# Start-up reordering: split of the up-condition rows into bf16 parts, bank choice for the first transposes and last up group, load queues, and row-sum placement

A Trainium2 kernel in raw Bass, reviewed for correctness before it was run.

## The reference

~~~python
import numpy as np
import jax
import jax.numpy as jnp
def _softmax(x, axis=-1):
    return jax.nn.softmax(x, axis=axis)
def _gelu(x):
    return jax.nn.gelu(x, approximate=True)
def _silu(x):
    return jax.nn.silu(x)
def _sigmoid(x):
    return jax.nn.sigmoid(x)
def _layernorm(x, axis=-1, eps=1e-05):
    m = jnp.mean(x, axis=axis, keepdims=True)
    v = jnp.var(x, axis=axis, keepdims=True)
    return (x - m) / jnp.sqrt(v + eps)
def _scatter_add(tgt, idx, src, axis=0):
    return tgt.at[idx].add(src)
def _segment_sum(src, seg, n):
    return jax.ops.segment_sum(src, seg, n)
kernel_name = 'mk_cond_resid_d1_seqx_r4_3925ba'
def setup_inputs(seed: int=0):
    np.random.seed(seed)
    _w = jnp.asarray
    def _rec_inputs():
        import jax
        import jax.numpy as jnp
        _rk = jax.random.key(seed)
        x = -0.000125 + 0.9999 * jax.random.normal(jax.random.fold_in(_rk, 1), (64, 64, 256), jnp.float32)
        _lenS = 64 - jax.random.randint(jax.random.fold_in(_rk, 7), (64,), 0, max(1, 64 // 4) + 1, jnp.int32)
        _lenS2 = 64 - jax.random.randint(jax.random.fold_in(_rk, 8), (64,), 0, max(1, 64 // 4) + 1, jnp.int32)
        cond_512 = 0.0061147 + 1.02565 * jax.random.normal(jax.random.fold_in(_rk, 11), (64, 128), jnp.float32)
        return (x, cond_512)
    x, cond_512 = _rec_inputs()
    def _L0_cond_setup():
        import jax, jax.numpy as jnp
        import numpy as np
        B, S, D, H, C = (8, 1024, 256, 64, 128)
        INIT_RANGE = 0.01
        key = jax.random.key(seed)
        ks = jax.random.split(key, 6)
        return {'hidden_states': jax.random.normal(ks[0], (B, S, D), dtype=jnp.float32), 'conditions': jax.random.normal(ks[1], (B, C), dtype=jnp.float32), 'down_project': jax.random.normal(ks[2], (D, H), dtype=jnp.float32) * INIT_RANGE, 'down_gamma': jax.random.normal(ks[3], (C, H), dtype=jnp.float32), 'down_beta': jnp.zeros((C, H), dtype=jnp.float32), 'up_project': jax.random.normal(ks[4], (H, D), dtype=jnp.float32) * INIT_RANGE, 'up_gamma': jax.random.normal(ks[5], (C, D), dtype=jnp.float32), 'up_beta': jnp.zeros((C, D), dtype=jnp.float32)}
    _L0_cond_all = _L0_cond_setup()
    _L0_cond_in = {k: v for k, v in _L0_cond_all.items() if k in ('down_project', 'down_gamma', 'down_beta', 'up_project', 'up_gamma', 'up_beta')}
    del _L0_cond_all
    return {'x': x, 'cond_512': cond_512, 'L0_cond_down_project': _L0_cond_in['down_project'], 'L0_cond_down_gamma': _L0_cond_in['down_gamma'], 'L0_cond_down_beta': _L0_cond_in['down_beta'], 'L0_cond_up_project': _L0_cond_in['up_project'], 'L0_cond_up_gamma': _L0_cond_in['up_gamma'], 'L0_cond_up_beta': _L0_cond_in['up_beta']}
def reference(x, cond_512, L0_cond_down_project, L0_cond_down_gamma, L0_cond_down_beta, L0_cond_up_project, L0_cond_up_gamma, L0_cond_up_beta):
    import jax
    import jax.numpy as jnp
    def _L0_cond_ref(hidden_states, conditions, down_project, down_gamma, down_beta, up_project, up_gamma, up_beta):
        import jax, jax.numpy as jnp
        import numpy as np
        B, S, D, H, C = (8, 1024, 256, 64, 128)
        INIT_RANGE = 0.01
        dg = conditions @ down_gamma
        db = conditions @ down_beta
        ug = conditions @ up_gamma
        ub = conditions @ up_beta
        w_down = down_project[None, :, :] * dg[:, None, :] + db[:, None, :]
        down = jnp.einsum('bsd,bdh->bsh', hidden_states, w_down)
        act = jax.nn.relu(down)
        w_up = up_project[None, :, :] * ug[:, None, :] + ub[:, None, :]
        up = jnp.einsum('bsh,bhd->bsd', act, w_up)
        return up + hidden_states
    x = x + _L0_cond_ref(x, cond_512, L0_cond_down_project, L0_cond_down_gamma, L0_cond_down_beta, L0_cond_up_project, L0_cond_up_gamma, L0_cond_up_beta)
    return x
_drawn_inputs = setup_inputs
def setup_inputs(seed=0):
    import zlib
    import numpy as np
    out = dict(_drawn_inputs(seed))
    spreads = {'L0_cond_down_beta': (0.0, 0.1), 'L0_cond_up_beta': (0.0, 0.1)}
    factors = {'L0_cond_down_project': 2.7, 'L0_cond_down_gamma': 2.726, 'L0_cond_up_gamma': 2.7}
    for name, (base, spread) in spreads.items():
        noise = np.random.default_rng([zlib.crc32(name.encode()), seed]).standard_normal(out[name].shape)
        drawn = base * np.exp(spread * noise) if base else spread * noise
        out[name] = jnp.asarray(drawn.astype(out[name].dtype))
    for name, factor in factors.items():
        out[name] = (out[name] * factor).astype(out[name].dtype)
    return out
~~~

## The kernel before

This version passed the check below.

~~~python
from contextlib import ExitStack
import concourse.bass as bass
from concourse import mybir
F32 = mybir.dt.float32
BF16 = mybir.dt.bfloat16
ALU = mybir.AluOpType
ACT = mybir.ActivationFunctionType
P = 128
B, S, D = 64, 64, 256
H, C = 64, 128
J = P // S
NQ = B // J
T = 4
NG = NQ // T
DC = D // P
NT = T * S
PARTS = 3
BH = B // 2
QH = NQ // 2
ACT_SLOTS = 4
W_SLOTS = 4
DVE_SUMS = 2
LAST_PIECES = ((0, 2), (2, 1), (3, 1))
WARM = (4, 2)
def adapter_kernel(nc, x, cond, down_project, down_gamma, down_beta,
                   up_project, up_gamma, up_beta, out):
    x_groups = x.rearrange("(g i j) s d -> g (j s) i d", i=T, j=J)
    out_groups = out.rearrange("(g i j) s d -> g (j s) i d", i=T, j=J)
    with ExitStack() as ctx:
        def sbuf(name, shape, dt=F32):
            return ctx.enter_context(nc.sbuf_tensor(name, shape, dt))
        def bank(name, dt=F32):
            return ctx.enter_context(nc.psum_tensor(name, [P, 512], dt))
        def sem(name):
            return ctx.enter_context(nc.semaphore(name))
        x_sb = sbuf("x_sb", [P, NG, T, D])
        out_sb = sbuf("out_sb", [P, NG, T, D])
        cond_sb = sbuf("cond_sb", [B, C])
        up_cond = sbuf("up_cond", [C, 2, D])
        down_cond = sbuf("down_cond", [C, 2, J, H])
        dp_sb = sbuf("dp_sb", [P, DC, H])
        up_sb = sbuf("up_sb", [P, 2, D])
        ident = sbuf("ident", [P, P])
        fold = sbuf("fold", [P, S])
        same_half = sbuf("same_half", [P, J, H])
        onehot = sbuf("onehot", [PARTS * BH, BH], BF16)
        spread = sbuf("spread", [PARTS * BH, BH, H], BF16)
        condT = sbuf("condT", [C, B])
        condT4 = sbuf("condT4", [C, PARTS + 1, BH])
        parts = sbuf("parts", [P, 2 * D], BF16)
        later_parts = sbuf("later_parts", [PARTS * BH, 2 * D], BF16)
        middle = sbuf("middle", [P, 2 * D], BF16)
        low = sbuf("low", [P, 2 * D], BF16)
        rest = sbuf("rest", [P, 2 * D])
        coef = sbuf("coef", [P, NG, 2, T])
        xT = sbuf("xT", [P, 2, DC, T, J, S])
        row_sum = sbuf("row_sum", [P, NG, T])
        sum_diag = sbuf("sum_diag", [P, 2, T, S])
        scaled = sbuf("scaled", [P, 2, 2, T, S])
        down_sum = sbuf("down_sum", [P, 2, T, S])
        act = sbuf("act", [P, ACT_SLOTS, T, P])
        w_mul = sbuf("w_mul", [P, W_SLOTS, 2 * D])
        w_add = sbuf("w_add", [P, W_SLOTS, 2 * D])
        w_up = sbuf("w_up", [P, NQ, D])
        xT_ps = [bank(f"xT_ps{c}") for c in range(DC)]
        down_ps = [bank(f"down_ps{n}") for n in range(2)]
        up_ps = [bank(f"up_ps{n}") for n in range(T // 2)]
        ug_ps = bank("ug_ps")
        ub_ps = bank("ub_ps")
        x_in = [sem(f"x_in{g}") for g in range(NG)]
        cond_in = sem("cond_in")
        up_cond_in = sem("up_cond_in")
        down_cond_in = sem("down_cond_in")
        dp_in = sem("dp_in")
        up_in = sem("up_in")
        out_done = sem("out_done")
        zeroed = sem("zeroed")
        ident_ready = sem("ident_ready")
        onehot_ready = sem("onehot_ready")
        fold_ready = sem("fold_ready")
        same_half_ready = sem("same_half_ready")
        spread_ready = sem("spread_ready")
        act_zeroed = sem("act_zeroed")
        condT_ps_ready = sem("condT_ps_ready")
        condT_ready = sem("condT_ready")
        coef_ps_ready = sem("coef_ps_ready")
        coef_ready = sem("coef_ready")
        rows_ps_ready = sem("rows_ps_ready")
        high_ready = sem("high_ready")
        rest_ready = sem("rest_ready")
        middle_ready = sem("middle_ready")
        rest2_ready = sem("rest2_ready")
        parts_ready = sem("parts_ready")
        low_ready = sem("low_ready")
        later_parts_in = sem("later_parts_in")
        xT_ps_ready = sem("xT_ps_ready")
        xT_ready = sem("xT_ready")
        dve_sums_ready = sem("dve_sums_ready")
        act_sums_ready = sem("act_sums_ready")
        sum_diag_ready = sem("sum_diag_ready")
        ugb_ps_ready = sem("ugb_ps_ready")
        w_mul_ready = sem("w_mul_ready")
        w_add_ready = sem("w_add_ready")
        w_up_ready = sem("w_up_ready")
        down_ps_ready = sem("down_ps_ready")
        scaled_ready = sem("scaled_ready")
        down_ready = sem("down_ready")
        act_ready = sem("act_ready")
        up_ps_ready = sem("up_ps_ready")
        out_ready = sem("out_ready")
        block = ctx.enter_context(nc.Block())
        STEPS = range(-2, NG + 1)
        @block.sync
        def _(sp):
            sp.dma_start(cond_sb[:, :], cond).then_inc(cond_in, 16)
            sp.dma_start(up_cond[:, 0, :], up_gamma).then_inc(up_cond_in, 16)
            sp.dma_start(x_sb[:, 0], x_groups[0]).then_inc(x_in[0], 16)
            sp.dma_start(dp_sb[:, :, :], down_project.rearrange("(c p) h -> p c h", p=P)).then_inc(dp_in, 16)
            for g in range(1, NG):
                sp.dma_start(x_sb[:, g], x_groups[g]).then_inc(x_in[g], 16)
                if g == 1:
                    for j in range(J):
                        sp.dma_start(up_sb[j * H:(j + 1) * H, :, :],
                                     up_project.unsqueeze(1).to_broadcast([H, 2, D])).then_inc(up_in, 16)
            last_block = slice(PARTS * BH, P)
            for part, (src, ready) in enumerate(((parts, high_ready), (middle, middle_ready), (low, low_ready))):
                sp.wait_ge(ready, 1)
                sp.dma_start(later_parts[part * BH:(part + 1) * BH, :], src[last_block, :]).then_inc(later_parts_in, 16)
            for g in range(NG - 1):
                sp.wait_ge(out_ready, 2 * (g + 1))
                sp.dma_start(out_groups[g], out_sb[:, g]).then_inc(out_done, 16)
            for n, (first, count) in enumerate(LAST_PIECES):
                sp.wait_ge(out_ready, 2 * (NG - 1) + first + count)
                tiles = slice(first, first + count)
                sp.dma_start(out_groups[NG - 1][:, tiles, :], out_sb[:, NG - 1, tiles, :]).then_inc(out_done, 16)
            sp.wait_ge(out_done, 16 * (NG - 1 + len(LAST_PIECES)))
        @block.gpsimd
        def _(pool):
            nc.gpsimd.memset(ident[:, :], 0.0).then_inc(zeroed, 1)
            pool.wait_ge(zeroed, 1)
            nc.gpsimd.affine_select(out=ident[:, :], in_=ident[:, :], compare_op=ALU.not_equal, fill=1.0,
                                    base=0, pattern=[[-1, P]], channel_multiplier=1).then_inc(ident_ready, 1)
            nc.gpsimd.memset(onehot[:, :], 0.0).then_inc(zeroed, 1)
            nc.gpsimd.memset(fold[:, :], 0.0).then_inc(zeroed, 1)
            pool.wait_ge(zeroed, 3)
            for part in range(PARTS):
                if part >= 1:
                    pool.wait_ge(onehot_ready, part)
                nc.gpsimd.affine_select(out=onehot[:, :], in_=onehot[:, :], compare_op=ALU.not_equal,
                                        fill=1.0, base=-BH * part, pattern=[[-1, BH]],
                                        channel_multiplier=1).then_inc(onehot_ready, 1)
            for j in range(J):
                if j >= 1:
                    pool.wait_ge(fold_ready, j)
                nc.gpsimd.affine_select(out=fold[:, :], in_=fold[:, :], compare_op=ALU.not_equal,
                                        fill=1.0, base=-S * j, pattern=[[-1, S]],
                                        channel_multiplier=1).then_inc(fold_ready, 1)
            nc.gpsimd.memset(act[:, :, :, :], 0.0).then_inc(act_zeroed, 1)
            def place_sums(g):
                pool.wait_ge(dve_sums_ready, g + 1)
                pool.wait_ge(act_sums_ready, (T - DVE_SUMS) * (g + 1))
                if g == 0:
                    pool.wait_ge(fold_ready, J)
                if g >= 2:
                    pool.wait_ge(down_ps_ready, g - 1)
                nc.gpsimd.tensor_tensor(sum_diag[:, g % 2], fold[:, :].unsqueeze(1).to_broadcast([P, T, S]),
                                        row_sum[:, g, :].unsqueeze(2).to_broadcast([P, T, S]),
                                        ALU.mult).then_inc(sum_diag_ready, 1)
            def add_w(n):
                pool.wait_ge(w_mul_ready, n + 1)
                pool.wait_ge(w_add_ready, n + 1)
                nc.gpsimd.tensor_tensor(w_up[:, 2 * n:2 * n + 2, :].rearrange("p q d -> p (q d)"),
                                        w_mul[:, n % W_SLOTS, :], w_add[:, n % W_SLOTS, :],
                                        ALU.add).then_inc(w_up_ready, 1)
            for s in STEPS:
                if s + 2 < NG:
                    place_sums(s + 2)
                if 0 <= s + 1 < NG:
                    add_w(2 * (s + 1))
                    add_w(2 * (s + 1) + 1)
        @block.scalar
        def _(act_e):
            act_e.dma_start(up_cond[:, 1, :], up_beta).then_inc(up_cond_in, 16)
            for k, src in enumerate((down_gamma, down_beta)):
                act_e.dma_start(down_cond[:, k], src.unsqueeze(1).to_broadcast([C, J, H])).then_inc(down_cond_in, 16)
            act_e.wait_ge(rows_ps_ready, 1)
            nc.scalar.activation(parts[:, :], ug_ps[:, :], ACT.Copy).then_inc(high_ready, 1)
            def move_xT(g):
                for c in range(DC):
                    act_e.wait_ge(xT_ps_ready, DC * g + c + 1)
                    if c == 0 and g >= 2:
                        act_e.wait_ge(down_ps_ready, g - 1)
                    nc.scalar.activation(xT[:, g % 2, c].rearrange("p i j s -> p (i j s)"), xT_ps[c][:, :],
                                         ACT.Copy).then_inc(xT_ready, 1)
            def row_sums(g):
                act_e.wait_ge(x_in[g], 16)
                for i in range(DVE_SUMS, T):
                    nc.scalar.activation(out_sb[:, g, i, :], x_sb[:, g, i, :], ACT.Copy,
                                         accum_out=row_sum[:, g, i:i + 1]).then_inc(act_sums_ready, 1)
            def move_ub(n):
                act_e.wait_ge(ugb_ps_ready, n + 1)
                if n >= W_SLOTS:
                    act_e.wait_ge(w_up_ready, n - W_SLOTS + 1)
                nc.scalar.activation(w_add[:, n % W_SLOTS, :], ub_ps[:, :], ACT.Copy).then_inc(w_add_ready, 1)
            def relu(g):
                act_e.wait_ge(down_ready, g + 1)
                if g == 0:
                    act_e.wait_ge(act_zeroed, 1)
                if g >= ACT_SLOTS:
                    act_e.wait_ge(up_ps_ready, 2 * (g - ACT_SLOTS + 1))
                for j in range(J):
                    rows = slice(j * H, (j + 1) * H)
                    nc.scalar.activation(act[rows, g % ACT_SLOTS, :, j * S:(j + 1) * S],
                                         down_sum[rows, g % 2], ACT.Relu).then_inc(act_ready, 1)
            for s in STEPS:
                if s + 2 < NG:
                    move_xT(s + 2)
                if 0 <= s + 1 < NG:
                    move_ub(2 * (s + 1))
                if 0 <= s < NG:
                    relu(s)
                if s + 2 < NG:
                    row_sums(s + 2)
                if 0 <= s + 1 < NG:
                    move_ub(2 * (s + 1) + 1)
        @block.vector
        def _(dve):
            nc.vector.memset(same_half[:, :, :], 0.0).then_inc(same_half_ready, 1)
            dve.wait_ge(same_half_ready, 1)
            for j in range(J):
                nc.vector.memset(same_half[j * S:(j + 1) * S, j, :], 1.0).then_inc(same_half_ready, 1)
            dve.wait_ge(condT_ps_ready, 1)
            nc.vector.tensor_copy(condT4[:, 0:PARTS, :], xT_ps[0][:, 0:BH].unsqueeze(1).to_broadcast(
                [C, PARTS, BH])).then_inc(condT_ready, 1)
            nc.vector.tensor_copy(condT4[:, PARTS, :], xT_ps[0][:, BH:B]).then_inc(condT_ready, 1)
            nc.vector.tensor_copy(condT[:, :], xT_ps[0][:, 0:B]).then_inc(condT_ready, 1)
            dve.wait_ge(onehot_ready, PARTS)
            for k in range(2):
                cols = slice(k * BH // 2, (k + 1) * BH // 2)
                nc.vector.tensor_copy(spread[:, cols, :], onehot[:, cols].unsqueeze(2).to_broadcast(
                    [PARTS * BH, BH // 2, H])).then_inc(spread_ready, 1)
            def move_coef():
                dve.wait_ge(coef_ps_ready, 1)
                for k in range(2):
                    for j in range(J):
                        rows = slice(j * H, (j + 1) * H)
                        src = down_ps[1][rows, k * B:(k + 1) * B].rearrange("p (g i j) -> p g i j", i=T, j=J)
                        nc.vector.tensor_copy(coef[rows, :, k, :], src[:, :, :, j]).then_inc(coef_ready, 1)
            def lower_parts():
                block = [slice(k * BH, (k + 1) * BH) for k in range(4)]
                last_two = slice(2 * BH, 4 * BH)
                dve.wait_ge(high_ready, 1)
                nc.vector.tensor_tensor(rest[:, :], ug_ps[:, :], parts[:, :], ALU.subtract).then_inc(rest_ready, 1)
                dve.wait_ge(rest_ready, 1)
                nc.vector.tensor_copy(middle[last_two, :], rest[last_two, :]).then_inc(middle_ready, 1)
                nc.vector.tensor_copy(parts[block[1], :], rest[block[1], :]).then_inc(parts_ready, 1)
                dve.wait_ge(middle_ready, 1)
                nc.vector.tensor_tensor(rest[last_two, :], rest[last_two, :], middle[last_two, :],
                                        ALU.subtract).then_inc(rest2_ready, 1)
                dve.wait_ge(rest2_ready, 1)
                nc.vector.tensor_copy(parts[block[2], :], rest[block[2], :]).then_inc(parts_ready, 1)
                nc.vector.tensor_copy(low[block[3], :], rest[block[3], :]).then_inc(low_ready, 1)
            def row_sums(g):
                dve.wait_ge(x_in[g], 16)
                nc.vector.tensor_reduce(row_sum[:, g, 0:DVE_SUMS], x_sb[:, g, 0:DVE_SUMS, :],
                                        mybir.AxisListType.X, ALU.add).then_inc(dve_sums_ready, 1)
            def multiply_w(n):
                dve.wait_ge(ugb_ps_ready, n + 1)
                if n == 0:
                    dve.wait_ge(up_in, 16 * J)
                if n >= W_SLOTS:
                    dve.wait_ge(w_up_ready, n - W_SLOTS + 1)
                nc.vector.tensor_tensor(w_mul[:, n % W_SLOTS, :], ug_ps[:, :],
                                        up_sb[:, :, :].rearrange("p k d -> p (k d)"), ALU.mult).then_inc(w_mul_ready, 1)
            def add_x(g):
                count, banks = (2, up_ps) if g < NG - 1 else (1, up_ps + [ug_ps, ub_ps])
                for n in range(T // count):
                    dve.wait_ge(up_ps_ready, 2 * g + n + 1)
                    tiles = slice(count * n, count * (n + 1))
                    nc.vector.scalar_tensor_tensor(
                        out=out_sb[:, g, tiles, :].rearrange("p i d -> p (i d)"),
                        in0=x_sb[:, g, tiles, :].rearrange("p i d -> p (i d)"), scalar=2.0,
                        in1=banks[n][:, 0:count * D], op0=ALU.mult, op1=ALU.add).then_inc(out_ready, 1)
            def scale_down(g):
                dve.wait_ge(down_ps_ready, g + 1)
                if g == 0:
                    dve.wait_ge(coef_ready, 2 * J)
                factors = coef[:, g].rearrange("p k i -> p (k i)").unsqueeze(2).to_broadcast([P, 2 * T, S])
                nc.vector.tensor_tensor(scaled[:, g % 2].rearrange("p k i s -> p (k i) s"),
                                        down_ps[g % 2][:, :].rearrange("p (n s) -> p n s", s=S),
                                        factors, ALU.mult).then_inc(scaled_ready, 1)
                dve.wait_ge(scaled_ready, g + 1)
                if g >= 2:
                    dve.wait_ge(act_ready, J * (g - 1))
                nc.vector.tensor_tensor(down_sum[:, g % 2], scaled[:, g % 2, 0], scaled[:, g % 2, 1],
                                        ALU.add).then_inc(down_ready, 1)
            for s in STEPS:
                if s == -2:
                    row_sums(0)
                    lower_parts()
                    move_coef()
                if s == -1:
                    multiply_w(0)
                    row_sums(1)
                    multiply_w(1)
                    scale_down(0)
                if s >= 0:
                    if s + 1 < NG:
                        scale_down(s + 1)
                        multiply_w(2 * (s + 1))
                    if s + 2 < NG:
                        row_sums(s + 2)
                    if s >= 1:
                        add_x(s - 1)
                    if s + 1 < NG:
                        multiply_w(2 * (s + 1) + 1)
        @block.tensor
        def _(pe):
            mm = nc.tensor.matmul
            pe.wait_ge(ident_ready, 1)
            def keep_warm(n):
                for _ in range(n):
                    mm(down_ps[0][:, 0:P], ident[:, :], ident[:, :], start=True, stop=True)
            keep_warm(WARM[0])
            pe.wait_ge(cond_in, 16)
            nc.tensor.transpose(xT_ps[0][:, 0:B], cond_sb[:, :], ident[0:B, 0:B]).then_inc(condT_ps_ready, 1)
            keep_warm(WARM[1])
            def coef_rows():
                pe.wait_ge(condT_ready, 3)
                pe.wait_ge(down_cond_in, 32)
                for k in range(2):
                    last = mm(down_ps[1][:, k * B:(k + 1) * B], down_cond[:, k].rearrange("p j h -> p (j h)"),
                              condT[:, :], start=True, stop=True)
                last.then_inc(coef_ps_ready, 1)
            def batch_rows():
                pe.wait_ge(condT_ready, 2)
                pe.wait_ge(up_cond_in, 32)
                mm(ug_ps[:, :], condT4[:, :, :].rearrange("p k b -> p (k b)"),
                   up_cond[:, :, :].rearrange("p k d -> p (k d)"), start=True, stop=True).then_inc(rows_ps_ready, 1)
            def transpose_x(g):
                pe.wait_ge(x_in[g], 16)
                for c in range(DC):
                    if g >= 1:
                        pe.wait_ge(xT_ready, DC * (g - 1) + c + 1)
                    elif c == 0:
                        pe.wait_ge(condT_ready, 3)
                    for i in range(T):
                        last = nc.tensor.transpose(xT_ps[c][:, i * P:(i + 1) * P],
                                                   x_sb[:, g, i, c * P:(c + 1) * P], ident[:, :])
                    last.then_inc(xT_ps_ready, 1)
            def spread_rows(n):
                if n == 0:
                    pe.wait_ge(parts_ready, 2)
                else:
                    pe.wait_ge(w_mul_ready, n)
                    pe.wait_ge(w_add_ready, n)
                if 2 * n == QH:
                    pe.wait_ge(later_parts_in, 16 * PARTS)
                if 2 * n < QH:
                    pe.wait_ge(spread_ready, 2 * J * n * 2 // BH + 1)
                for q in (2 * n, 2 * n + 1):
                    first = J * (q % QH)
                    pick = spread[:, first:first + J, :].rearrange("p b h -> p (b h)")
                    for k, rows in enumerate((ug_ps, ub_ps)):
                        last = mm(rows[:, (q % 2) * D:(q % 2 + 1) * D], pick,
                                  (parts if q < QH else later_parts)[0:PARTS * BH, k * D:(k + 1) * D],
                                  start=True, stop=True)
                last.then_inc(ugb_ps_ready, 1)
            def down(g):
                pe.wait_ge(xT_ready, DC * (g + 1))
                if g == 0:
                    pe.wait_ge(dp_in, 16)
                    pe.wait_ge(same_half_ready, 1 + J)
                if g == 1:
                    pe.wait_ge(coef_ready, 2 * J)
                if g >= 2:
                    pe.wait_ge(scaled_ready, g - 1)
                for c in range(DC):
                    for j in range(J):
                        mm(down_ps[g % 2][j * H:(j + 1) * H, 0:NT], dp_sb[:, c, :],
                           xT[:, g % 2, c, :, j, :], start=c == 0, stop=c == DC - 1)
                pe.wait_ge(sum_diag_ready, g + 1)
                mm(down_ps[g % 2][:, NT:2 * NT], same_half[:, :, :].rearrange("p j h -> p (j h)"),
                   sum_diag[:, g % 2].rearrange("p i s -> p (i s)"), start=True, stop=True).then_inc(down_ps_ready, 1)
            def up(g):
                pe.wait_ge(act_ready, J * (g + 1))
                count, banks = (2, up_ps) if g < NG - 1 else (1, up_ps + [ug_ps, ub_ps])
                for n in range(T // count):
                    pe.wait_ge(w_up_ready, 2 * g + count * n // 2 + 1)
                    if g >= 1 and n < len(up_ps):
                        pe.wait_ge(out_ready, 2 * (g - 1) + n + 1)
                    if n == len(up_ps):
                        pe.wait_ge(w_mul_ready, NQ // 2)
                        pe.wait_ge(w_add_ready, NQ // 2)
                    for i in range(count * n, count * (n + 1)):
                        last = mm(banks[n][:, (i % count) * D:(i % count + 1) * D], act[:, g % ACT_SLOTS, i, :],
                                  w_up[:, T * g + i, :], start=True, stop=True)
                    last.then_inc(up_ps_ready, 1)
            batch_rows()
            transpose_x(0)
            coef_rows()
            transpose_x(1)
            spread_rows(0)
            down(0)
            spread_rows(1)
            for s in range(NG + 1):
                if s + 1 < NG:
                    down(s + 1)
                if 1 <= s < NG - 2:
                    transpose_x(s + 2)
                if s + 1 < NG:
                    spread_rows(2 * (s + 1))
                if s == 0:
                    transpose_x(2)
                if s >= 1:
                    up(s - 1)
                if s + 1 < NG:
                    spread_rows(2 * (s + 1) + 1)
_INS = ['x', 'cond_512', 'L0_cond_down_project', 'L0_cond_down_gamma', 'L0_cond_down_beta',
        'L0_cond_up_project', 'L0_cond_up_gamma', 'L0_cond_up_beta']
def kernel(**inputs):
    import numpy as _np
    import concourse.bacc as _bacc
    from concourse import mybir as _mybir
    from concourse.bass_utils import run_bass_kernel_spmd as _run
    nc = _bacc.Bacc("TRN2", target_bir_lowering=False, num_devices=1)
    arrays, args = {}, []
    for name in _INS:
        a = _np.ascontiguousarray(inputs[name])
        arrays[f"in_{name}"] = a
        args.append(nc.dram_tensor(f"in_{name}", a.shape, _mybir.dt.from_np(a.dtype), kind="ExternalInput").ap())
    args.append(nc.dram_tensor("out_0", (B, S, D), F32, kind="ExternalOutput").ap())
    adapter_kernel(nc, *args)
    r = _run(nc, [arrays], core_ids=[0])
    return r.results[0]["out_0"]
~~~

## The change

The change shortens the path to the first useful matmuls and the tail of the last group. The bf16 middle part for the first half of the batch moves to the Scalar engine, and the low part is produced by one subtraction that writes bf16 directly. The first group's transposes go into the idle `up_ps` banks, so they need not wait for the condition transpose to leave `xT_ps[0]`. The down-side loads follow the first x groups on the SP queue, row sums run one step earlier, and the last group starts in `ug_ps` and `ub_ps` while `up_ps` is still being drained.

~~~diff
--- before.py
+++ after.py
@@ -88,10 +88,10 @@
         rows_ps_ready = sem("rows_ps_ready")
         high_ready = sem("high_ready")
         rest_ready = sem("rest_ready")
         middle_ready = sem("middle_ready")
-        rest2_ready = sem("rest2_ready")
-        parts_ready = sem("parts_ready")
+        middle0_ready = sem("middle0_ready")
+        low0_ready = sem("low0_ready")
         low_ready = sem("low_ready")
         later_parts_in = sem("later_parts_in")
         xT_ps_ready = sem("xT_ps_ready")
         xT_ready = sem("xT_ready")
@@ -114,12 +114,14 @@
         def _(sp):
             sp.dma_start(cond_sb[:, :], cond).then_inc(cond_in, 16)
             sp.dma_start(up_cond[:, 0, :], up_gamma).then_inc(up_cond_in, 16)
             sp.dma_start(x_sb[:, 0], x_groups[0]).then_inc(x_in[0], 16)
-            sp.dma_start(dp_sb[:, :, :], down_project.rearrange("(c p) h -> p c h", p=P)).then_inc(dp_in, 16)
             for g in range(1, NG):
                 sp.dma_start(x_sb[:, g], x_groups[g]).then_inc(x_in[g], 16)
                 if g == 1:
+                    sp.dma_start(dp_sb[:, :, :], down_project.rearrange("(c p) h -> p c h", p=P)).then_inc(dp_in, 16)
+                    for k, src in enumerate((down_gamma, down_beta)):
+                        sp.dma_start(down_cond[:, k], src.unsqueeze(1).to_broadcast([C, J, H])).then_inc(down_cond_in, 16)
                     for j in range(J):
                         sp.dma_start(up_sb[j * H:(j + 1) * H, :, :],
                                      up_project.unsqueeze(1).to_broadcast([H, 2, D])).then_inc(up_in, 16)
             last_block = slice(PARTS * BH, P)
@@ -180,19 +182,24 @@
                     add_w(2 * (s + 1) + 1)
         @block.scalar
         def _(act_e):
             act_e.dma_start(up_cond[:, 1, :], up_beta).then_inc(up_cond_in, 16)
-            for k, src in enumerate((down_gamma, down_beta)):
-                act_e.dma_start(down_cond[:, k], src.unsqueeze(1).to_broadcast([C, J, H])).then_inc(down_cond_in, 16)
             act_e.wait_ge(rows_ps_ready, 1)
             nc.scalar.activation(parts[:, :], ug_ps[:, :], ACT.Copy).then_inc(high_ready, 1)
+            def middle_part():
+                rows = slice(BH, 2 * BH)
+                act_e.wait_ge(rest_ready, 1)
+                nc.scalar.activation(parts[rows, :], rest[rows, :], ACT.Copy).then_inc(middle0_ready, 1)
             def move_xT(g):
+                banks = up_ps if g == 0 else xT_ps
                 for c in range(DC):
                     act_e.wait_ge(xT_ps_ready, DC * g + c + 1)
                     if c == 0 and g >= 2:
                         act_e.wait_ge(down_ps_ready, g - 1)
-                    nc.scalar.activation(xT[:, g % 2, c].rearrange("p i j s -> p (i j s)"), xT_ps[c][:, :],
+                    nc.scalar.activation(xT[:, g % 2, c].rearrange("p i j s -> p (i j s)"), banks[c][:, :],
                                          ACT.Copy).then_inc(xT_ready, 1)
+                    if g == 0 and c == 0:
+                        middle_part()
             def row_sums(g):
                 act_e.wait_ge(x_in[g], 16)
                 for i in range(DVE_SUMS, T):
                     nc.scalar.activation(out_sb[:, g, i, :], x_sb[:, g, i, :], ACT.Copy,
@@ -212,18 +219,24 @@
                     rows = slice(j * H, (j + 1) * H)
                     nc.scalar.activation(act[rows, g % ACT_SLOTS, :, j * S:(j + 1) * S],
                                          down_sum[rows, g % 2], ACT.Relu).then_inc(act_ready, 1)
             for s in STEPS:
+                if s == 0:
+                    move_ub(2)
                 if s + 2 < NG:
                     move_xT(s + 2)
-                if 0 <= s + 1 < NG:
+                if 0 <= s + 1 < NG and s != 0:
                     move_ub(2 * (s + 1))
                 if 0 <= s < NG:
                     relu(s)
-                if s + 2 < NG:
-                    row_sums(s + 2)
+                if s == -2:
+                    row_sums(0)
+                if s == -1:
+                    row_sums(1)
                 if 0 <= s + 1 < NG:
                     move_ub(2 * (s + 1) + 1)
+                if s >= -1 and s + 3 < NG:
+                    row_sums(s + 3)
         @block.vector
         def _(dve):
             nc.vector.memset(same_half[:, :, :], 0.0).then_inc(same_half_ready, 1)
             dve.wait_ge(same_half_ready, 1)
@@ -252,15 +265,12 @@
                 dve.wait_ge(high_ready, 1)
                 nc.vector.tensor_tensor(rest[:, :], ug_ps[:, :], parts[:, :], ALU.subtract).then_inc(rest_ready, 1)
                 dve.wait_ge(rest_ready, 1)
                 nc.vector.tensor_copy(middle[last_two, :], rest[last_two, :]).then_inc(middle_ready, 1)
-                nc.vector.tensor_copy(parts[block[1], :], rest[block[1], :]).then_inc(parts_ready, 1)
                 dve.wait_ge(middle_ready, 1)
-                nc.vector.tensor_tensor(rest[last_two, :], rest[last_two, :], middle[last_two, :],
-                                        ALU.subtract).then_inc(rest2_ready, 1)
-                dve.wait_ge(rest2_ready, 1)
-                nc.vector.tensor_copy(parts[block[2], :], rest[block[2], :]).then_inc(parts_ready, 1)
-                nc.vector.tensor_copy(low[block[3], :], rest[block[3], :]).then_inc(low_ready, 1)
+                for rows, dst, done in ((block[2], parts, low0_ready), (block[3], low, low_ready)):
+                    nc.vector.tensor_tensor(dst[rows, :], rest[rows, :], middle[rows, :],
+                                            ALU.subtract).then_inc(done, 1)
             def row_sums(g):
                 dve.wait_ge(x_in[g], 16)
                 nc.vector.tensor_reduce(row_sum[:, g, 0:DVE_SUMS], x_sb[:, g, 0:DVE_SUMS, :],
                                         mybir.AxisListType.X, ALU.add).then_inc(dve_sums_ready, 1)
@@ -272,9 +282,9 @@
                     dve.wait_ge(w_up_ready, n - W_SLOTS + 1)
                 nc.vector.tensor_tensor(w_mul[:, n % W_SLOTS, :], ug_ps[:, :],
                                         up_sb[:, :, :].rearrange("p k d -> p (k d)"), ALU.mult).then_inc(w_mul_ready, 1)
             def add_x(g):
-                count, banks = (2, up_ps) if g < NG - 1 else (1, up_ps + [ug_ps, ub_ps])
+                count, banks = (2, up_ps) if g < NG - 1 else (1, [ug_ps, ub_ps] + up_ps)
                 for n in range(T // count):
                     dve.wait_ge(up_ps_ready, 2 * g + n + 1)
                     tiles = slice(count * n, count * (n + 1))
                     nc.vector.scalar_tensor_tensor(
@@ -303,14 +313,18 @@
                     multiply_w(0)
                     row_sums(1)
                     multiply_w(1)
                     scale_down(0)
+                    row_sums(2)
                 if s >= 0:
+                    if s == 0:
+                        multiply_w(2)
                     if s + 1 < NG:
                         scale_down(s + 1)
+                    if 1 <= s < NG - 1:
                         multiply_w(2 * (s + 1))
-                    if s + 2 < NG:
-                        row_sums(s + 2)
+                    if s + 3 < NG:
+                        row_sums(s + 3)
                     if s >= 1:
                         add_x(s - 1)
                     if s + 1 < NG:
                         multiply_w(2 * (s + 1) + 1)
@@ -337,21 +351,23 @@
                 pe.wait_ge(up_cond_in, 32)
                 mm(ug_ps[:, :], condT4[:, :, :].rearrange("p k b -> p (k b)"),
                    up_cond[:, :, :].rearrange("p k d -> p (k d)"), start=True, stop=True).then_inc(rows_ps_ready, 1)
             def transpose_x(g):
+                banks = up_ps if g == 0 else xT_ps
                 pe.wait_ge(x_in[g], 16)
                 for c in range(DC):
-                    if g >= 1:
+                    if g >= 2:
                         pe.wait_ge(xT_ready, DC * (g - 1) + c + 1)
-                    elif c == 0:
+                    elif g == 1 and c == 0:
                         pe.wait_ge(condT_ready, 3)
                     for i in range(T):
-                        last = nc.tensor.transpose(xT_ps[c][:, i * P:(i + 1) * P],
+                        last = nc.tensor.transpose(banks[c][:, i * P:(i + 1) * P],
                                                    x_sb[:, g, i, c * P:(c + 1) * P], ident[:, :])
                     last.then_inc(xT_ps_ready, 1)
             def spread_rows(n):
                 if n == 0:
-                    pe.wait_ge(parts_ready, 2)
+                    pe.wait_ge(middle0_ready, 1)
+                    pe.wait_ge(low0_ready, 1)
                 else:
                     pe.wait_ge(w_mul_ready, n)
                     pe.wait_ge(w_add_ready, n)
                 if 2 * n == QH:
@@ -383,25 +399,28 @@
                 mm(down_ps[g % 2][:, NT:2 * NT], same_half[:, :, :].rearrange("p j h -> p (j h)"),
                    sum_diag[:, g % 2].rearrange("p i s -> p (i s)"), start=True, stop=True).then_inc(down_ps_ready, 1)
             def up(g):
                 pe.wait_ge(act_ready, J * (g + 1))
-                count, banks = (2, up_ps) if g < NG - 1 else (1, up_ps + [ug_ps, ub_ps])
+                count, banks = (2, up_ps) if g < NG - 1 else (1, [ug_ps, ub_ps] + up_ps)
                 for n in range(T // count):
                     pe.wait_ge(w_up_ready, 2 * g + count * n // 2 + 1)
-                    if g >= 1 and n < len(up_ps):
-                        pe.wait_ge(out_ready, 2 * (g - 1) + n + 1)
-                    if n == len(up_ps):
+                    if g == 0 and n == 0:
+                        pe.wait_ge(xT_ready, DC)
+                    if g >= 1 and banks[n] in up_ps:
+                        pe.wait_ge(out_ready, 2 * (g - 1) + up_ps.index(banks[n]) + 1)
+                    if banks[n] is ug_ps:
                         pe.wait_ge(w_mul_ready, NQ // 2)
+                    if banks[n] is ub_ps:
                         pe.wait_ge(w_add_ready, NQ // 2)
                     for i in range(count * n, count * (n + 1)):
                         last = mm(banks[n][:, (i % count) * D:(i % count + 1) * D], act[:, g % ACT_SLOTS, i, :],
                                   w_up[:, T * g + i, :], start=True, stop=True)
                     last.then_inc(up_ps_ready, 1)
             batch_rows()
             transpose_x(0)
-            coef_rows()
             transpose_x(1)
             spread_rows(0)
+            coef_rows()
             down(0)
             spread_rows(1)
             for s in range(NG + 1):
                 if s + 1 < NG:
~~~

## The check

The check is the build for the chip, then a run in the instruction-level simulator with its race detector on. The run must end, and the outputs must be finite and agree with the reference within bounds. The ways it can end:

A. it passes
B. a data race: two accesses to the same memory (SBUF, PSUM or DRAM) that nothing orders, a PSUM bank conflict among them
C. a semaphore race: a wait that different increments can meet, or an increment or clear that is not ordered with a wait and can change what the wait sees
D. deadlock or hang: instructions wait on each other for ever, whether the build finds the cycle, the simulator stops, or the run times out
E. NaN or inf turns up in an output or on the way
F. wrong values: finite, but they differ from the reference by more than the check allows
G. a read of memory that was never written or still holds another tile's data, or an access out of bounds
H. the build refuses the kernel: no space, an operand or instruction that the hardware rules do not allow, or a check of the builder such as low-precision accumulation
I. the chip stops the program with an error

## The review, before the run

**bf16 parts (`parts`, `rest`, `middle`, `low`).**
- ACT writes all of `parts` (`high_ready`). DVE reads it for `rest` (`rest_ready`).
- ACT then overwrites rows 32–63 after `act_e.wait_ge(rest_ready, 1)`. That wait orders both the overwrite against DVE's read and ACT's second write against its first.
- DVE overwrites rows 64–95 only after its own `rest_ready` and `middle_ready` waits.
- `rest` is never rewritten now, so ACT and DVE only read it together.
- SP's DMA reads rows 96–127, which nobody rewrites.
- PE waits for `middle0_ready` and `low0_ready`. Both follow `rest`, so rewriting `ug_ps` in `spread_rows(0)` is safe against both of its readers.
- Blocks 1 and 2 hold the same batch rows, so ACT's middle and DVE's middle agree. The low part is still rounded once to bf16.
- Both inputs of each new subtraction start in one quadrant (64, then 96). No use of `parts_ready` or `rest2_ready` remains.

**`up_ps` for the first transposes.**
- Nothing touches these banks earlier, and four 128-column transposes fill each one before ACT reads all 512 columns.
- `up(0)` overwrites them after `pe.wait_ge(xT_ready, DC)`, which is both moves of group 0.

**`xT_ps`.**
- `transpose_x(1)` now carries `condT_ready` 3, which covers DVE's three reads of bank 0. Bank 1 is fresh.
- `transpose_x(2)` waits for `xT_ready` 3 and 4, exactly the moves of group 1.
- Later groups keep `DC*(g-1)+c+1`.

**`coef_rows` after `spread_rows(0)`.** `spread_rows(0)` needs `lower_parts`, `middle_part` and `spread_ready` 1, none of them behind `move_coef`, so there is no cycle. `down(1)` still waits for `coef_ready` 4 before reusing `down_ps[1]`.

**Trip counts.**
- DVE runs `multiply_w` 0, 1, 2, 3, then 4 to 15 in order.
- ACT runs `move_ub` 0, 1, 2, 3, then 4 to 15.
- Row sums run 0 to 7 once on each engine: ACT takes 0 and 1 explicitly and `s+3` from `s=-1`; DVE reaches group 2 at the end of `s=-1`.
- `dve_sums_ready` reaches 8 and `act_sums_ready` 16, always in group order.

**Deadlock at the reordered step 0.**
- ACT's `move_ub(2)` needs `spread_rows(2)`, which follows `down(1)`.
- `down(1)` needs `xT_ready` 4, `coef_ready` 4 and `sum_diag_ready` 2, all available from step -1 work.
- `spread_rows(2)` needs `w_mul_ready` and `w_add_ready` 2, also step -1.
- `transpose_x(2)` then frees `move_xT(2)`, and `spread_rows(3)` needs count 3 from `multiply_w(2)` and `move_ub(2)`. The chain closes.
- Later steps have only earlier row sums, which wait on x loads alone.

**ACT's scratch output in `out_sb`.** It is written earlier than before. It precedes `add_x(g)` through `act_sums_ready`, `sum_diag_ready`, `down`, `relu` and `up_ps_ready`.

**Last group.**
- The order is ug, ub, up0, up1.
- ug waits for `w_mul_ready` 16 and ub for `w_add_ready` 16, the last readers of each.
- up0 waits for `out_ready` 13 and up1 for 14, which are `add_x(6)`.
- `w_up_ready` waits are 15, 15, 16, 16 for tiles 28 to 31.
- `add_x(7)` uses the same bank list and waits for `up_ps_ready` 15 to 18. The final DMAs wait for `out_ready` 16, 17 and 18.

**Loads.** Both `down_cond` DMAs share one semaphore, and the only wait is the full 32. `dp_in` has one DMA and a wait of 16. SP issues them before any of its waits.

**Least trusted.** `banks[n] in up_ps` and `up_ps.index(...)` compare tensor handles. Identity matches first, and handles with distinct names should compare unequal, so this should build. The bf16 output of the subtraction is elementwise, not an accumulation.

Chances: A 91%, B 3%, C 1%, D 1%, E 0.5%, F 1%, G 0.5%, H 1.5%, I 0.5%.

Forecast: A.

## The result

The version passed the check.

## Why

The version passed, so the explanation is the ordering in the code. No earlier failing try and no run with a part left out is shown. Every slip named below is not run.

**`parts` rows 32–63.** ACT writes all of `parts`, then writes these rows again in `middle_part`. DVE reads `parts` between the two writes, for `rest`. `act_e.wait_ge(rest_ready, 1)` puts the second write after that read and after `rest` exists. Without it, ACT could overwrite the high part while DVE still subtracts it.

**`ug_ps` before `spread_rows(0)`.** ACT's copy (`high_ready`) and DVE's subtraction (`rest_ready`) both read the bank. `middle0_ready` and `low0_ready` each come after `rest`, so PE overwrites the bank only after both reads. PE needs both semaphores for the data: one marks rows 32–63, the other rows 64–95.

**`coef_rows` after `spread_rows(0)`.** On DVE, `lower_parts()` stands before `move_coef()`. On PE, `spread_rows(0)` stands before `coef_rows()`. PE's wait on `low0_ready` therefore needs nothing that stands behind DVE's wait on `coef_ps_ready`. With the two DVE calls swapped, each engine would wait for the other for ever.

**First transposes.** `transpose_x(0)` uses fresh `up_ps` banks. `transpose_x(1)` is now the first to overwrite the condition transpose in `xT_ps[0]`, and it carries `pe.wait_ge(condT_ready, 3)`. Losing that wait would leave DVE's third copy, into `condT`, open to a race, because `batch_rows` waits only for 2. Group 2 waits for `xT_ready` 3 and 4, the two moves of group 1. In `up(0)`, `pe.wait_ge(xT_ready, DC)` repeats what PE already waited for in `down(0)`, so that line is not what keeps `up_ps` safe.

**Reordered step 0.** `multiply_w(2)` and `move_ub(2)` come first in their engines' step. On PE, `down(1)` and `spread_rows(2)` need only work from earlier steps. The guards `1 <= s < NG - 1` and `s != 0` keep each call single, so n runs from 0 to 15 once on each engine. A second `multiply_w(2)` would raise `w_mul_ready` to 4 too early, and `add_w(3)` could read an unfinished slot.

**Last group.** The list now starts with `ug_ps`, and its guard moved with it: `if banks[n] is ug_ps:` waits for `w_mul_ready` 16. Had the test stayed `n == len(up_ps)`, the first tile would wait only for `act_ready` 16 and `w_up_ready` 15, which imply no more than `w_mul_ready` 15. `multiply_w(15)` could then still be reading `ug_ps`. The `up_ps` banks wait for `out_ready` 13 and 14, the two pieces of `add_x(6)`. `add_x(7)` uses the same list and waits for `up_ps_ready` 15 to 18.

**Numerics.** The low part is still subtracted and rounded once to bf16. In the first half of the batch, the middle part that is used comes from ACT, while the low part is taken from DVE's middle. The two fit together exactly only if both engines round alike. A difference of one bf16 step in the middle would be about 2^-16 of the value, so a pass within bounds, whose size is not shown, need not mean that they do. The pass also gives no timing, so whether the change is faster is not settled.

## On a chip

The Trainium skill's "PSUM — Partial Sum Buffer" says that two engines in one bank and quadrant at once raise an error on the chip; by the code, the waits named above keep the changed bank reuses apart, but no chip run is shown. Whether ScalarE and VectorE round fp32 to bf16 alike on silicon rests on nothing shown.

## The review in hindsight

The forecast was right. What decided it was following each moved operation to its wait with numbers: `low0_ready` and `middle0_ready` against the readers of `ug_ps`, `xT_ready` 3 and 4 for group 2, and 16, 13, 14 and 15 to 18 for the last group. The step-0 chain was followed across PE, ACT and DVE rather than assumed.

Two steps are looser than they read. "Blocks 1 and 2 hold the same batch rows, so ACT's middle and DVE's middle agree" proves only that the inputs are equal. That the two engines round alike was not checked, and the pass shows only that any difference stayed within the bounds. And "`up(0)` overwrites them after `pe.wait_ge(xT_ready, DC)`" is true, but `down(0)` on the same engine already gave that order.

The place named as least trusted, the list tests on tensor handles, built and ran.

## What to carry to other kernels

When buffers or banks are reordered in a list, check that each guard follows the bank and not the list position, and work out what the remaining waits imply in numbers. When one call is pulled out of a loop, count its trips again and see that its old place is closed for that trip. When work moves to another engine, list the readers and writers of each buffer again, and compare the code order of both engines for a cycle.
